# A change to a kernel

A Trainium2 kernel in raw Bass. Each change is traced through the code before it is run; then its result is given, and at the end why.

## The inputs

From the reference program:

~~~python
kernel_name = 'mk_hybrid_d1_jaxref_r4_891d67'
~~~

The reference program's inputs, by name, type and shape:

~~~text
L0_attn_a_x: float32 [8, 512, 256]
L0_attn_a_w_qkv: float32 [256, 3072]
L0_attn_a_w_out: float32 [1024, 256]
L0_attn_a_b_out: float32 [256]
L0_attn_b_w_aq: float32 [256, 8, 128]
L0_attn_b_w_ak: float32 [256, 8, 128]
L0_attn_b_w_av: float32 [256, 8, 128]
L0_attn_b_w_ao: float32 [8, 128, 256]
L0_ffn_norm_w: float32 [256]
L0_ffn_gate_w: float32 [8, 256]
L0_ffn_gate_b: float32 [8]
L0_ffn_mlp1_w: float32 [8, 512, 256]
L0_ffn_mlp1_b: float32 [8, 512]
L0_ffn_mlp2_w: float32 [8, 256, 256]
L0_ffn_mlp2_b: float32 [8, 256]
~~~

## The kernel

This version passes the check below. Parts that the changes do not touch are left out, as marked.

~~~python
from contextlib import ExitStack
import numpy as np
import concourse.bass as bass
from concourse import mybir
F32 = mybir.dt.float32
F32R = mybir.dt.float32r
I32 = mybir.dt.int32
U32 = mybir.dt.uint32
ALU = mybir.AluOpType
ACT = mybir.ActivationFunctionType
AX = mybir.AxisListType.X
NB, N, D = 8, 512, 256
# ... lines 13 to 37 left out
def program(nc, T):
# ... lines 39 to 43 left out
    with ctx:
# ... lines 45 to 75 left out
        M = sb("M", [128, TT, 2, E])
# ... lines 77 to 108 left out
        r_ms, r_rk, r_op, r_sl, r_c = (sem(n) for n in ("r_ms", "r_rk", "r_op", "r_sl", "r_c"))
# ... lines 110 to 115 left out
        class Phase:
            def __init__(self, s, nx):
# ... lines 118 to 128 left out
                self.v_top, self.v_w = sem("v_top" + s), sem("v_w" + s)
                self.p_rs = [sem("p_rs0" + s), sem("p_rs1" + s)]
                self.p_r2, self.p_xs = sem("p_r2" + s), sem("p_xs" + s)
                self.d_x = [sem(f"d_x{i}{s}") for i in range(nx)]
                self.d_h, self.d_r = sem("d_h" + s), sem("d_r" + s)
        def gate_buffers(b):
            return (b("st", [128, 2, TT, 6]), b("mv", [128, 2, TT, 2]), b("ve", [128, 2, TT]),
                    b("rstd", [128, 2, TT]), b("hh", [128, TT, D]), b("ss", [128, TT]),
                    b("r2", [128, TT]), b("lg", [128, TT, E]), b("v8", [128, TT, E]), b("i8", [128, TT, E], U32),
                    b("if8", [128, TT, E]), b("dv", [128, TT]))
        def top_two(e, q, piece, bt, lg, v8, i8, if8, dv):
            g0 = bt * TT
            if piece == 0:
                e.wait_ge(q.m_lg, bt + 1)
                if bt:
                    e.wait_ge(q.v_w, 3 * bt)
                e.tensor_tensor(lg[:], bank[7][:, 0:TT * E].rearrange("p (t k) -> p t k", k=E),
                                gb[:].rearrange("p (a k) -> p a k", a=1).broadcast_to([128, TT, E]),
                                ALU.add).then_inc(q.v_lg, 1)
            elif piece == 1:
                e.wait_ge(q.v_lg, bt + 1)
                for t in range(TT):
                    e.max(v8[:, t], lg[:, t]).then_inc(q.v_top, 1)
            elif piece == 2:
                e.wait_ge(q.v_top, 11 * bt + 4)
                for t in range(TT):
                    e.max_index(i8[:, t], v8[:, t], lg[:, t]).then_inc(q.v_top, 1)
            elif piece == 3:
                e.wait_ge(q.v_top, 11 * bt + 8)
                e.tensor_copy(if8[:], i8[:]).then_inc(q.v_top, 1)
                e.tensor_tensor(dv[:], v8[:, :, 1], v8[:, :, 0], ALU.subtract).then_inc(q.v_top, 1)
                io = cst[:, C_I8:C_I8 + E].rearrange("p (a k) -> p a k", a=1).broadcast_to([128, TT, E])
                e.wait_ge(q.v_top, 11 * bt + 9)
                e.tensor_tensor(M[:, :, 0], io, if8[:, :, 0:1].broadcast_to([128, TT, E]), ALU.is_equal)
                e.tensor_tensor(M[:, :, 1], io, if8[:, :, 1:2].broadcast_to([128, TT, E]),
                                ALU.is_equal).then_inc(q.v_top, 1)
            else:
                e.wait_ge(q.a_ev, bt + 1)
                e.tensor_scalar(w1[:, g0:g0 + TT], dv[:], 1.0, None, ALU.add).then_inc(q.v_w, 1)
                e.wait_ge(q.v_w, 3 * bt + 1)
                e.reciprocal(w1[:, g0:g0 + TT], w1[:, g0:g0 + TT]).then_inc(q.v_w, 1)
                e.wait_ge(q.v_w, 3 * bt + 2)
                e.tensor_tensor(w2[:, g0:g0 + TT], w1[:, g0:g0 + TT], dv[:], ALU.mult).then_inc(q.v_w, 1)
        def keep_warm(e, m, n):
            for _ in range(n):
                e.matmul(bank[5][:, 0:128], m, m, start=True, stop=True)
        def rank(e, ph, bt):
            s = NB * ph + bt
            o, m = bank[7], Ms[:, s % 2]
            e.wait_ge(r_ms, s + 1)
            e.matmul(o[:, 0:TT * E], cst[:, C_TRI:C_TRI + 128], m[:, 0:TT].rearrange("p t k -> p (t k)"), start=True, stop=False)
            if bt:
                e.wait_ge(r_c, s)
            e.matmul(o[:, 0:TT * E], ones[:], m[:, TT:TT + 1].broadcast_to([128, TT, E]), start=False, stop=False)
            for t in range(TT - 1):
                i = e.matmul(o[:, (t + 1) * E:TT * E], ones[:], m[:, t:t + 1].broadcast_to([128, TT - 1 - t, E]),
                             start=False, stop=t == TT - 2)
            i.then_inc(r_rk, 1)
        def route(e, q, ph, bt, piece):
            s = NB * ph + bt
            m = Ms[:, s % 2]
            if piece == 0:
                e.wait_ge(q.v_top, 11 * bt + 10)
                if s > 1:
                    e.wait_ge(r_rk, s - 1)
                if bt == 0:
                    e.tensor_copy(m[:, TT], cst[:, C_B8:C_B8 + E])
                e.tensor_tensor(m[:, 0:TT], M[:, :, 0], M[:, :, 1], ALU.add).then_inc(r_ms, 1)
            elif piece == 1:
                e.wait_ge(r_ms, s + 1)
                e.reduce_sum(Ms[:, (s + 1) % 2, TT], m.rearrange("p t k -> p k t"), AX).then_inc(r_c, 1)
            elif piece == 2:
                e.wait_ge(r_rk, s + 1)
                e.tensor_tensor(pr[:], M[:], bank[7][:, 0:TT * E].rearrange("p (t a k) -> p t a k", a=1, k=E).broadcast_to(
                    [128, TT, 2, E]), ALU.mult).then_inc(r_op, 1)
            elif piece == 3:
                e.wait_ge(r_op, 2 * s + 1)
                e.reduce_sum(dF[:], pr[:], AX).then_inc(r_op, 1)
            else:
                e.wait_ge(r_op, 2 * s + 2)
                if s:
                    e.wait_ge(d_sc, 128 * s)
                e.tensor_copy(dI[:], dF[:]).then_inc(r_sl, 1)
        def put_ids(e, ph, bt, n):
            s = NB * ph + bt
            t, j = divmod(n, 2)
            if n == 0:
                e.wait_ge(r_sl, s + 1)
            if s == 0 and n == 0:
                e.wait_ge(d_z, 32)
            if bt == K1 and n == 0:
                e.wait_ge(d_id, 32 * ph + 16)
            col = C_TOK + 2 * (bt * TT + t) + j
            e.indirect_dma_start(slotD[ph], bass.IndirectOffsetOnAxis(ap=dI[:, t, j:j + 1], axis=0), cst[:, col:col + 1],
                                 None).then_inc(d_sc, 16)
        Gs = []
        def gather(e, ph, q, a):
# ... lines 226 to 342 left out
        def attention_a():
# ... lines 344 to 350 left out
            with c:
# ... lines 352 to 368 left out
                sts, mvs, ves, rstds, hh, ss, r2, lg, v8, i8, if8, dv = gate_buffers(b)
# ... lines 370 to 389 left out
                def tensor(e):
# ... lines 391 to 521 left out
                    def gate_turn(bt, kc):
                        e.wait_ge(q.a_h, bt + 1)
                        if kc == 0:
                            e.wait_ge(q.v_x1, 2 * bt + 2)
                            if bt < NB - 1:
                                e.wait_ge(v_v, 8 * bt + 16)
                        else:
                            e.wait_ge(q.a_hT, 2 * bt + 1)
                        turn4(hh, kc, q.m_h)
                    def gate_logits(bt):
                        e.wait_ge(q.a_hT, 2 * bt + 2)
                        if bt == 0:
                            e.wait_ge(v_gw, 1)
                        for t in range(TT):
                            for kc in range(2):
                                i = e.matmul(bank[7][:, t * E:(t + 1) * E], hT[:, kc, t * 128:(t + 1) * 128],
                                             gw[:, kc], start=kc == 0, stop=kc == 1)
                        i.then_inc(q.m_lg, 1)
# ... lines 540 to 554 left out
                    for u in range(NU):
                        bt, p = divmod(u, 8)
                        nx = bt + 1 < NB
                        for hl in range(2):
# ... lines 559 to 574 left out
                            if p in (1, 2) and hl == 0 and nx:
# ... lines 576 to 591 left out
                            if p == 3 and bt and hl:
                                if bt == NB - 1:
                                    e.wait_ge(r_tab, 1)
                                gate_turn(bt - 1, 0)
                            if p == 4 and bt and hl == 0:
                                gate_turn(bt - 1, 1)
                        if p == 4 and bt:
                            gate_logits(bt - 1)
                        attend(u)
                    return outproj, gate_turn, gate_logits
                def scalar(e):
# ... lines 603 to 650 left out
                    def gate_in(bt):
                        e.wait_ge(q.v_xl, 4 * bt + 4)
                        e.wait_ge(q.p_r2, 5 * bt + 5)
                        if bt:
                            e.wait_ge(q.d_h, 16 * bt)
                            e.wait_ge(q.m_h, 2 * bt)
                        for t in range(TT):
                            i = e.activation(hh[:, t], xn[:, t], ACT.Copy, scale=r2[:, t:t + 1])
                        i.then_inc(q.a_h, 1)
                    def gate_high(bt, kc):
                        e.wait_ge(q.m_h, 2 * bt + kc + 1)
                        if kc == 0 and bt:
                            e.wait_ge(q.m_lg, bt)
                        if kc == 0 and bt == 0:
                            e.wait_ge(d_w1o, 32 * E)
                        e.copy(hT[:, kc], bank[7][:]).then_inc(q.a_hT, 1)
                    def ratio(bt):
                        e.wait_ge(q.v_top, 11 * bt + 10)
                        e.activation(dv[:], dv[:], ACT.Exp).then_inc(q.a_ev, 1)
# ... lines 670 to 685 left out
                    for u in range(NU):
                        bt, p = divmod(u, 8)
                        nx = bt + 1 < NB
                        for hl in range(2):
# ... lines 690 to 695 left out
                            if p == 3 and hl == 0 and bt:
                                gate_in(bt - 1)
# ... lines 698 to 704 left out
                            if p in (1, 2) and hl == 0 and nx:
                                x_high(bt + 1, p - 1)
                            if p == 3 and bt and hl:
                                gate_high(bt - 1, 0)
                            if p == 4 and bt and hl == 0:
                                gate_high(bt - 1, 1)
                        heads(u)
                    return gate_in, gate_high, ratio
                def vector(e):
# ... lines 714 to 741 left out
                    def x_low(bt, kc):
                        e.wait_ge(q.a_xT, turned(bt, kc))
                        e.tensor_tensor(xTl[:, bt % 2, kc], x_bank(bt, kc)[:], xTh[:, bt % 2, kc].bitcast(F32),
                                        ALU.subtract).then_inc(q.v_xT, 1)
# ... lines 746 to 796 left out
                    def between(u, s):
                        bt, p = divmod(u, 8)
                        at = 10 * p + s
                        if bt:
# ... lines 801 to 806 left out
                            elif at == 48:
                                top_two(e, q, 0, bt - 1, lg, v8, i8, if8, dv)
                            elif at == 49:
                                top_two(e, q, 1, bt - 1, lg, v8, i8, if8, dv)
                            elif at == 50:
                                top_two(e, q, 2, bt - 1, lg, v8, i8, if8, dv)
                            elif at == 51:
                                top_two(e, q, 3, bt - 1, lg, v8, i8, if8, dv)
                            elif at == 53:
                                top_two(e, q, 4, bt - 1, lg, v8, i8, if8, dv)
                            elif at == 54:
                                route(e, q, 0, bt - 1, 0)
                            elif at == 58:
                                route(e, q, 0, bt - 1, 1)
                            elif at in (60, 61, 62):
                                route(e, q, 0, bt - 1, at - 58)
# ... lines 823 to 856 left out
                    x_low(0, 0)
                    x_low(0, 1)
# ... lines 859 to 879 left out
                    for u in range(NU):
                        bt, p = divmod(u, 8)
                        nx = bt + 1 < NB
                        for hl in range(2):
# ... lines 884 to 893 left out
                            if p in (1, 2) and hl and nx:
                                x_low(bt + 1, p - 1)
# ... lines 896 to 910 left out
                    return residual, stats, gather_stats, normal, (lg, v8, i8, if8, dv)
                def gpsimd(e):
                    def deviation(w, bt):
                        e.wait_ge(q.v_st[w], 5 * bt + 5)
                        e.tensor_scalar(ves[:, w], mvs[:, w, :, 1], 1e-5, None, ALU.add).then_inc(q.p_rs[w], 1)
                        e.wait_ge(q.p_rs[w], 2 * bt + 1)
                        e.tensor_tensor(rstds[:, w], ves[:, w], mhalf[:], ALU.pow).then_inc(q.p_rs[w], 1)
# ... lines 918 to 957 left out
                    deviation(0, 0)
# ... lines 959 to 964 left out
                    for u in range(NU):
# ... lines 966 to 974 left out
                        if p == 1 and bt:
                            deviation(1, bt - 1)
                            mean_square(bt - 1)
                        if u == 0:
                            deviation(0, 1)
                        if p == 7 and bt + 2 < NB:
                            deviation(0, bt + 2)
# ... lines 982 to 991 left out
                    return deviation, mean_square, residual
# ... lines 993 to 1043 left out
        def attention_b(experts_finals, q_a):
# ... lines 1045 to 1052 left out
            with c:
# ... lines 1054 to 1071 left out
                sts, mvs, ves, rstds, hh, ss, r2, lg, v8, i8, if8, dv = gate_buffers(b)
# ... lines 1073 to 1085 left out
                def tensor(e):
# ... lines 1087 to 1207 left out
                    def gate_turn(bt, kc):
                        e.wait_ge(q.a_h, bt + 1)
                        if kc == 0:
                            e.wait_ge(q.v_x1, 2 * bt + 2)
                        else:
                            e.wait_ge(q.a_hT, 2 * bt + 1)
                        turn4(hh, kc, q.m_h)
                    def gate_logits(bt):
                        e.wait_ge(q.a_hT, 2 * bt + 2)
                        for t in range(TT):
                            for kc in range(2):
                                i = e.matmul(bank[7][:, t * E:(t + 1) * E], hT[:, kc, t * 128:(t + 1) * 128],
                                             gw[:, kc], start=kc == 0, stop=kc == 1)
                        i.then_inc(q.m_lg, 1)
                    experts_over(e)
                    keep_warm(e, ident, 30)
                    for t in range(TT):
                        e.wait_ge(q.v_xn, t + 1)
                        for kc in range(2):
                            i = e.transpose(bank[7 - 7 * kc][:, t * 128:(t + 1) * 128], xn[:, t, kc * 128:(kc + 1) * 128], ident)
                            if t == TT - 1:
                                i.then_inc(q.m_x, 1)
                    proj(0)
                    proj(1)
                    for t in (3, 2, 1, 0):
                        scores(0, t)
                    for u in range(NU):
                        bt, p = divmod(u, 8)
                        nx = bt + 1 < NB
                        if u + 1 < NU:
                            scores(u + 1, 3)
                            scores(u + 1, 2)
                            if p == 6 and bt:
                                e.wait_ge(q.v_xT, turned(min(bt + 1, NB - 1), 1))
                                e.wait_ge(q.v_lg, bt)
# ... lines 1243 to 1251 stand in the diff
                            scores(u + 1, 1)
                            scores(u + 1, 0)
                            turn_p(u, 2)
                        else:
                            for part in range(3):
                                turn_p(u, part)
                        if p == 0 and bt:
                            outproj(bt - 1, 0)
                        if u == 0:
                            proj(2)
                        if u + 3 < NU:
                            proj(u + 3)
                        if p == 0 and bt:
                            outproj(bt - 1, 1)
                        if p == 1 and bt == NB - 1:
                            e.wait_ge(q.v_x1, 2 * bt)
                            tally(e, 1, 0)
# ... lines 1269 to 1281 stand in the diff
                def scalar(e):
                    def x_high(bt, kc):
                        e.wait_ge(q.m_x, turned(bt, kc))
                        if bt:
                            e.wait_ge(q.m_qk, 16 * bt)
                            e.wait_ge(q.m_v, 8 * bt)
                        e.copy(xTh[:, kc], bank[7 - 7 * kc][:]).then_inc(q.a_xT, 1)
                    def high(u):
                        for j, H in enumerate((Qh, Kh)):
                            e.wait_ge(p_rf, 2 * u + j + 1)
                            if u > 1 and j == 0:
                                e.wait_ge(q.m_s, 3 * u - 3)
                            e.copy(H[:, u % 2], rf[:, j]).then_inc(q.a_q, 1)
                    def v_copy(g, t):
                        e.wait_ge(q.m_v, 4 * g + t + 1)
                        if g > 1 and t == 0:
                            e.wait_ge(q.m_o, 4 * g - 4)
                        e.copy(V[:, g % 2, t], bank[t % 2][:]).then_inc(a_v, 1)
                    def exps(u, half):
                        pb = u % 2
                        if half == 0:
                            e.wait_ge(q.v_mx, 4 * u + 4)
                            if u > 1:
                                e.wait_ge(q.v_rc, u - 1)
                        for t in (2 * half, 2 * half + 1):
                            ps = P[:, pb, OFF[t]:OFF[t] + (t + 1) * 128]
                            i = e.activation(ps, ps, ACT.Exp, bias=mn[:, pb, t:t + 1], scale=-1.0,
                                             accum_out=rs[:, pb, t:t + 1])
                        if half:
                            i.then_inc(q.a_exp, 1)
                    def scale(u):
# ... lines 1313 to 1330 left out
                    def gate_in(bt):
                        e.wait_ge(q.v_xl, 4 * bt + 4)
                        e.wait_ge(q.p_r2, 5 * bt + 5)
                        if bt:
                            e.wait_ge(q.d_h, 16 * bt)
                            e.wait_ge(q.m_h, 2 * bt)
                        for t in range(TT):
                            i = e.activation(hh[:, t], xl[:, t], ACT.Copy, scale=r2[:, t:t + 1])
                        i.then_inc(q.a_h, 1)
                    def gate_high(bt, kc):
                        e.wait_ge(q.m_h, 2 * bt + kc + 1)
                        if kc == 0 and bt:
                            e.wait_ge(q.m_lg, bt)
                        e.copy(hT[:, kc], bank[7][:]).then_inc(q.a_hT, 1)
                    def weigh(bt):
                        e.wait_ge(d_yg, 32 * bt)
                        for t in range(TT):
                            for j in range(2):
                                g = bt * TT + t
                                i = e.activation(yg[:, t, j], yg[:, t, j], ACT.Copy, scale=(w1, w2)[j][:, g:g + 1])
                        i.then_inc(a_yw, 1)
                    def ratio(bt):
                        e.wait_ge(q.v_top, 11 * bt + 10)
                        e.activation(dv[:], dv[:], ACT.Exp).then_inc(q.a_ev, 1)
                    experts_over(e)
                    x_high(0, 0)
                    x_high(0, 1)
                    for t in range(TT):
                        v_copy(0, t)
                    high(0)
                    exps(0, 0)
                    exps(0, 1)
                    high(1)
                    scale(0)
                    for u in range(NU):
                        bt, p = divmod(u, 8)
                        nx = bt + 1 < NB
                        copy_p(u, 0)
                        if p == 5 and nx:
# ... lines 1370 to 1377 stand in the diff
                        if u + 1 < NU:
                            exps(u + 1, 0)
                        if v:
                            v_copy((u + 3) // 4, 1)
                        if u + 1 < NU:
                            exps(u + 1, 1)
                        if v:
                            v_copy((u + 3) // 4, 2)
                            v_copy((u + 3) // 4, 3)
                        if u == 0:
# ... lines 1388 to 1404 stand in the diff
                def vector(e):
                    def combine(bt, n):
                        t, j = divmod(n, 2)
                        g, x = bt * TT + t, X[:, bt % 3, t]
                        if n == 0:
                            e.wait_ge(q.d_x[bt % 3], 16 * (bt // 3) + 16)
                        if bt == 0 and j == 0:
                            e.wait_ge(d_st[4 + t], 48)
                        elif n == 0:
                            e.wait_ge(d_yg, 32 * bt)
                        if j:
                            e.wait_ge(v_cb, 8 * bt + n)
                        e.scalar_tensor_tensor(x, yg[:, t, j], (w1, w2)[j][:, g:g + 1], x, ALU.mult,
                                               ALU.add).then_inc(v_cb, 1)
                    def stats(w, bt, t):
                        if bt == 0 and w == 0:
                            e.wait_ge(v_cb, 2 * t + 2)
                        elif t == 0 and w == 0:
                            if bt < 2:
                                e.wait_ge(v_cb, 8 * bt + 8)
                            else:
                                e.wait_ge(p_cb, 8 * bt - 8)
                        elif t == 0:
                            e.wait_ge(q.v_x1, 2 * bt + 2)
                        e.bn_stats(sts[:, w, t], X[:, bt % 3, t]).then_inc(q.v_st[w], 1)
                    def gather_stats(w, bt):
                        e.wait_ge(q.v_st[w], statistics(w, bt) - 1)
                        for t in range(TT):
                            i = e.bn_aggr(mvs[:, w, t], sts[:, w, t])
                        i.then_inc(q.v_st[w], 1)
                    def first(t):
# ... lines 1436 to 1451 left out
                    def x_low(bt, kc):
                        e.wait_ge(q.a_xT, turned(bt, kc))
                        e.tensor_tensor(xTl[:, kc], bank[7 - 7 * kc][:], xTh[:, kc].bitcast(F32),
                                        ALU.subtract).then_inc(q.v_xT, 1)
# ... lines 1456 to 1462 left out
                        e.tensor_tensor(r[:, 0], o[:], tab[:, 1], ALU.mult)
                        e.tensor_tensor(r[0:64, 1], o[64:128, :], tab[64:128, 2], ALU.mult)
                        e.tensor_tensor(r[64:128, 1], o[0:64, :], tab[0:64, 2], ALU.mult).then_inc(v_rp, 1)
                    def maxima(u, t):
                        pb, w = u % 2, (t + 1) * 128
                        e.wait_ge(q.m_s, 3 * u + min(4 - t, 3))
                        if u > 1 and t == 3:
                            e.wait_ge(q.m_t, 3 * u - 3)
                        e.tensor_tensor_reduce(out=P[:, pb, OFF[t]:OFF[t] + w], in0=score(u, t),
                                               in1=tab[:, 0, 512 - w:512], scale=-1.0 / 128, scalar=3e38, op0=ALU.add,
                                               op1=ALU.min, accum_out=mn[:, pb, t:t + 1]).then_inc(q.v_mx, 1)
                    def invert(u):
                        e.wait_ge(q.a_exp, u + 1)
                        if u > 1:
                            e.wait_ge(q.n_p, u - 1)
                        e.reciprocal(rc[:, u % 2], rs[:, u % 2]).then_inc(q.v_rc, 1)
                    def residual(bt, half):
                        e.wait_ge(q.m_y, 2 * bt + half + 1)
                        xh = X[:, bt % 3, 2 * half:2 * half + 2]
                        e.tensor_tensor(xh, bank[7][:].rearrange("p (t d) -> p t d", t=2), xh,
                                        ALU.add).then_inc(q.v_x1, 1)
                    AT_LIST = (12, 13, 14, 15, 16, 17, 18, 19, 20, 23, 24, 25, 26, 27, 28, 34)
                    def between(u, s):
                        bt, p = divmod(u, 8)
                        at = 7 * p + s
                        if bt:
                            if at in (5, 6):
                                stats(1, bt - 1, 2 * (at - 5))
                                stats(1, bt - 1, 2 * (at - 5) + 1)
                            elif at == 7:
                                gather_stats(1, bt - 1)
# ... lines 1494 to 1507 stand in the diff
                            elif at in (40, 41, 42, 43, 44, 45):
                                places(e, 1, 0, at - 40)
                        if bt + 2 < NB:
                            if at in (50, 51, 52, 53):
                                stats(0, bt + 2, at - 50)
                            elif at == 54:
                                gather_stats(0, bt + 2)
                        if bt and bt + 1 < NB and at in (2, 3):
                            normal(0, bt + 1, 2 * (at - 2))
                            normal(0, bt + 1, 2 * (at - 2) + 1)
                        if bt == 0:
                            if 3 <= at < 11:
                                combine(1, at - 3)
                            elif at in (11, 12):
                                stats(0, 1, 2 * (at - 11))
                                stats(0, 1, 2 * (at - 11) + 1)
                            elif at == 13:
                                gather_stats(0, 1)
                            elif at in (17, 18):
                                normal(0, 1, 2 * (at - 17))
                                normal(0, 1, 2 * (at - 17) + 1)
                    experts_over(e)
                    first(0)
                    first(1)
                    normal(0, 0, 0)
                    first(2)
                    normal(0, 0, 1)
                    first(3)
                    normal(0, 0, 2)
                    normal(0, 0, 3)
                    x_low(0, 0)
                    x_low(0, 1)
                    for u in range(2):
                        rope(u, 0)
                        rope(u, 1)
                    for t in (3, 2, 1, 0):
                        maxima(0, t)
                    invert(0)
                    for u in range(NU):
                        bt, p = divmod(u, 8)
                        nx = bt + 1 < NB
# ... lines 1549 to 1556 stand in the diff
                            residual(bt - 1, 0)
                        if u == 0:
                            rope(2, 0)
                            rope(2, 1)
                        v = (u + 3) % 4 == 0
                        if u + 1 < NU and (v or u + 3 >= NU):
                            invert(u + 1)
                        if u + 3 < NU:
                            rope(u + 3, 0)
                            if not v:
                                invert(u + 1)
                            rope(u + 3, 1)
                        if p == 0 and bt:
# ... lines 1570 to 1577 stand in the diff
                        e.wait_ge(q.v_st[w], statistics(w, bt))
                        e.tensor_scalar(ves[:, w], mvs[:, w, :, 1], 1e-5, None, ALU.add).then_inc(q.p_rs[w], 1)
                        e.wait_ge(q.p_rs[w], deviations(w, bt) - 1)
                        e.tensor_tensor(rstds[:, w], ves[:, w], mhalf[:], ALU.pow).then_inc(q.p_rs[w], 1)
                    def first_deviation(t):
                        e.wait_ge(q.v_st[0], 2 * t + 2)
                        e.tensor_scalar(ves[:, 0, t:t + 1], mvs[:, 0, t, 1:2], 1e-5, None, ALU.add).then_inc(q.p_rs[0], 1)
                        e.wait_ge(q.p_rs[0], 2 * t + 1)
                        e.tensor_tensor(rstds[:, 0, t:t + 1], ves[:, 0, t:t + 1], mhalf[:, 0:1], ALU.pow).then_inc(q.p_rs[0], 1)
                    def mean_square(bt):
                        e.wait_ge(q.p_rs[1], deviations(1, bt))
                        e.tensor_tensor(ss[:], mvs[:, 1, :, 1], rstds[:, 1], ALU.mult).then_inc(q.p_r2, 1)
                        e.wait_ge(q.p_r2, 5 * bt + 1)
                        e.tensor_tensor(ss[:], ss[:], rstds[:, 1], ALU.mult).then_inc(q.p_r2, 1)
                        e.wait_ge(q.p_r2, 5 * bt + 2)
                        e.tensor_scalar(ss[:], ss[:], EPS, None, ALU.add).then_inc(q.p_r2, 1)
                        if bt:
                            e.wait_ge(q.a_h, bt)
                        e.wait_ge(q.p_r2, 5 * bt + 3)
                        e.tensor_tensor(r2[:], ss[:], mhalf[:], ALU.pow).then_inc(q.p_r2, 2)
                    def residual(bt):
                        e.wait_ge(q.a_h, bt + 1)
                        e.tensor_tensor(xl[:], X[:, bt % 3], xl[:], ALU.add).then_inc(q.p_xs, 1)
                    def combine(bt):
                        e.wait_ge(q.d_x[bt % 3], 16 * (bt // 3) + 16)
                        e.wait_ge(a_yw, bt - 1)
                        for j in range(2):
                            for t in range(TT):
                                x = X[:, bt % 3, t]
                                if j:
                                    e.wait_ge(p_cb, 8 * (bt - 2) + t + 1)
                                e.tensor_tensor(x, x, yg[:, t, j], ALU.add).then_inc(p_cb, 1)
                    def rope(u, j):
                        e.wait_ge(v_rp, 2 * u + j + 1)
                        if u:
                            e.wait_ge(q.a_q, 2 * (u - 1) + j + 1)
                            e.wait_ge(p_lo, 2 * (u - 1) + j + 1)
                        e.tensor_tensor(rf[:, j], rp[:, j, 0], rp[:, j, 1], ALU.add).then_inc(p_rf, 1)
                    def low(u):
                        for j, (H, L) in enumerate(((Qh, Ql), (Kh, Kl))):
                            e.wait_ge(q.a_q, 2 * u + j + 1)
                            if u > 1 and j == 0:
                                e.wait_ge(q.m_s, 3 * u - 3)
                            e.tensor_tensor(L[:, u % 2], rf[:, j], H[:, u % 2].bitcast(F32), ALU.subtract).then_inc(p_lo, 1)
                    experts_over(e)
                    for t in range(TT):
                        first_deviation(t)
                    rope(0, 0)
                    rope(0, 1)
                    low(0)
                    rope(1, 0)
                    rope(1, 1)
                    low(1)
                    for u in range(NU):
# ... lines 1632 to 1639 stand in the diff
                            low(2)
                        if p == 2 and bt == 0:
                            deviation(0, 1)
                        if p == 1 and bt:
                            deviation(1, bt - 1)
                            mean_square(bt - 1)
                        if p == 5 and bt + 2 < NB:
                            combine(bt + 2)
                        if u + 3 < NU:
                            rope(u + 3, 0)
                            rope(u + 3, 1)
                        if p == 3 and bt:
                            residual(bt - 1)
# ... lines 1653 to 1658 stand in the diff
                        if p == 0 and bt > 1:
                            for n in range(4, 8):
                                put_ids(e, 1, bt - 2, n)
                    return deviation, mean_square, residual
                def fetch(e, bt):
                    if bt == 0:
                        for t in range(TT):
                            for j in range(2):
                                e.dma_start(yg[:, t, j], chosen(0, j, 0)[:, t]).then_inc(d_st[4 + t], 16)
                        return
                    if bt < 3:
                        e.wait_ge(v_cb, 8 * bt)
                    else:
                        e.wait_ge(p_cb, 8 * bt - 16)
                    for j in range(2):
                        e.dma_start(yg[:, :, j], chosen(0, j, bt)).then_inc(d_yg, 16)
                def fetch_x(e, bt):
                    if bt > 2:
                        e.wait_ge(q.p_xs, bt - 2)
                    e.dma_start(X[:, bt % 3], rDv[0][bt]).then_inc(q.d_x[bt % 3], 16)
                def sync(e):
                    def store(bt):
                        e.wait_ge(q.a_h, bt + 1)
                        e.dma_start(hDv[1][bt], hh[:]).then_inc(q.d_h, 16)
                        e.wait_ge(q.p_xs, bt + 1)
                        e.dma_start(rDv[1][bt], xl[:]).then_inc(q.d_r, 16)
                    e.wait_ge(q_a.m_y, 2 * NB)
                    e.wait_ge(q_a.p_xs, NB)
                    e.wait_ge(q_a.d_r, 16 * NB)
                    for bt in range(3):
                        fetch_x(e, bt)
# ... lines 1690 to 1710 left out
        def experts(ph, q):
# ... lines 1712 to 1717 left out
            with c:
# ... lines 1719 to 1752 left out
                def tensor(e, late):
                    outproj, gate_turn, gate_logits = late
# ... lines 1755 to 1815 left out
                    for a in range(NS):
# ... lines 1817 to 1824 left out
                        elif a == 7:
                            gate_turn(BL, 0)
                        elif a == 8:
                            gate_turn(BL, 1)
                        elif a == 9:
                            gate_logits(BL)
# ... lines 1831 to 1838 left out
                def scalar(e, late):
                    gate_in, gate_high, ratio = late
# ... lines 1841 to 1878 left out
                    for a in range(NS):
# ... lines 1880 to 1887 left out
                        if a == 4:
                            gate_in(BL)
                        elif a == 7:
                            gate_high(BL, 0)
                        elif a == 8:
                            gate_high(BL, 1)
# ... lines 1894 to 1903 left out
                def vector(e, late):
                    residual, stats, gather_stats, normal, top = late
                    def x_low(a):
                        k = a % 2
                        src = bank[2][:, 0:256].rearrange("p (a b) -> p a b", a=2)
                        e.wait_ge(a_fx, T0 + a + 1)
                        e.tensor_tensor(XTl[:, k], src, XTh[:, k].bitcast(F32), ALU.subtract).then_inc(v_fx, 1)
# ... lines 1911 to 1929 left out
                    def behind(a):
# ... lines 1931 to 1939 left out
                        elif a in (9, 10, 11, 12):
                            top_two(e, q, a - 9, BL, *top)
                        elif a == 13:
                            route(e, q, ph, BL, 0)
                        elif a == 14:
                            top_two(e, q, 4, BL, *top)
                            route(e, q, ph, BL, 1)
                        elif a == 15:
                            route(e, q, ph, BL, 2)
                        elif a == 16:
                            route(e, q, ph, BL, 3)
                            route(e, q, ph, BL, 4)
# ... lines 1952 to 1959 left out
                    x_low(0)
                    x_low(1)
# ... lines 1962 to 1964 left out
                    x_low(2)
                    for a in range(NS):
                        if a % 4 == 2 and a > 17 and a // 4 <= 15 and not last:
                            split(a // 4 - 4)
                        if a + 3 < NS:
                            x_low(a + 3)
# ... lines 1971 to 1985 left out
                def gpsimd(e, late):
                    deviation, mean_square, residual = late
# ... lines 1988 to 1996 left out
                    for a in range(NS):
# ... lines 1998 to 2003 left out
                        if a == 2:
                            deviation(1, BL)
# ... lines 2006 to 2172 left out
~~~

## The check

Each version is built for the chip and then run in the instruction-level simulator with its race detector on. The run must end, and the outputs must be finite and agree with the reference within bounds. A version can fail by a data race, a semaphore race, a deadlock, NaN or inf, wrong values, a read of memory that it has not written, or a refusal by the build. The simulator fills memory that was never written with NaN and refuses most reads of bytes that still belong to an earlier tile.

## Change 1, to the kernel above

~~~diff
--- before.py
+++ after.py
@@ -188,7 +188,7 @@
             s = NB * ph + bt
             m = Ms[:, s % 2]
             if piece == 0:
-                e.wait_ge(q.v_top, 11 * bt + 10)
+                e.wait_ge(q.v_top, 11 * bt + 11)
                 if s > 1:
                     e.wait_ge(r_rk, s - 1)
                 if bt == 0:
@@ -1243,9 +1243,9 @@
                                 if bt == NB - 1:
                                     e.wait_ge(r_st, 9)
                                 rank(e, 1, bt - 1)
+                            if p == 3 and bt:
+                                gate_turn(bt - 1, 1)
                             turn_p(u, 0)
-                            if p == 4 and bt:
-                                gate_logits(bt - 1)
                             if p == 5 and nx:
                                 xpose(bt + 1, 1)
                             turn_p(u, 1)
@@ -1269,13 +1269,13 @@
                         if p == 5 and bt == NB - 1:
                             e.wait_ge(q.v_lg, bt)
                             pick(e, 1, 0)
-                        if p == 3 and bt:
+                        if p == 2 and bt:
                             if bt == NB - 1:
                                 e.wait_ge(r_tab, steps(1, 0) + 1)
                             gate_turn(bt - 1, 0)
+                        if p == 3 and bt:
+                            gate_logits(bt - 1)
                         attend(u)
-                        if p == 3 and bt:
-                            gate_turn(bt - 1, 1)
                         if p == 4 and nx:
                             xpose(bt + 1, 0)
                     return outproj, gate_turn, gate_logits
@@ -1370,8 +1370,12 @@
                             x_high(bt + 1, 1)
                         copy_p(u, 1)
                         copy_p(u, 2)
+                        if p == 3 and bt:
+                            gate_high(bt - 1, 1)
                         if u and u + 2 < NU:
                             high(u + 2)
+                        if p == 0 and bt and bt + 2 < NB:
+                            weigh(bt + 2)
                         v = u + 3 < NU and (u + 3) % 4 == 0
                         if v:
                             v_copy((u + 3) // 4, 0)
@@ -1388,17 +1392,15 @@
                             high(2)
                         if u + 1 < NU:
                             scale(u + 1)
-                        if p == 4 and bt:
+                        if p == 5 and bt:
                             ratio(bt - 1)
+                        if p == 1 and bt:
+                            gate_in(bt - 1)
                         if p == 2 and bt:
-                            gate_in(bt - 1)
-                        if p == 3 and bt:
                             gate_high(bt - 1, 0)
-                        if p == 1 and bt + 2 < NB:
-                            weigh(bt + 2)
+                        if p == 1 and bt == 0:
+                            weigh(2)
                         heads(u)
-                        if p == 3 and bt:
-                            gate_high(bt - 1, 1)
                         if p == 4 and nx:
                             x_high(bt + 1, 0)
                     return gate_in, gate_high, ratio
@@ -1494,14 +1496,20 @@
                             elif at in (10, 11):
                                 normal(1, bt - 1, 2 * (at - 10))
                                 normal(1, bt - 1, 2 * (at - 10) + 1)
-                            elif at in (29, 30, 31, 32, 33):
-                                top_two(e, q, at - 29, bt - 1, lg, v8, i8, if8, dv)
-                            elif at == 37:
+                            elif at == 29:
+                                top_two(e, q, 0, bt - 1, lg, v8, i8, if8, dv)
+                            elif at == 39:
+                                for n in (1, 2, 3):
+                                    top_two(e, q, n, bt - 1, lg, v8, i8, if8, dv)
                                 route(e, q, 1, bt - 1, 0)
+                                route(e, q, 1, bt - 1, 1)
                             elif at == 40:
-                                route(e, q, 1, bt - 1, 1)
-                            elif at in (46, 47, 48):
-                                route(e, q, 1, bt - 1, at - 44)
+                                top_two(e, q, 4, bt - 1, lg, v8, i8, if8, dv)
+                            elif at == 46:
+                                route(e, q, 1, bt - 1, 2)
+                                route(e, q, 1, bt - 1, 3)
+                            elif at == 53:
+                                route(e, q, 1, bt - 1, 4)
                         if bt == NB - 1:
                             if at in AT_LIST:
                                 listing(e, 1, 0, AT_LIST.index(at))
@@ -1549,8 +1557,8 @@
                         if u + 1 < NU:
                             for t in (3, 2, 1, 0):
                                 maxima(u + 1, t)
-                                if p == 5 and nx and t == 2:
-                                    x_low(bt + 1, 1)
+                                if p == 5 and nx and t in (2, 0):
+                                    x_low(bt + 1, 1 - t // 2)
                                 between(u, 3 - t)
                         between(u, 4)
                         if p == 0 and bt:
@@ -1570,8 +1578,6 @@
                             residual(bt - 1, 1)
                         between(u, 5)
                         between(u, 6)
-                        if p == 4 and nx:
-                            x_low(bt + 1, 0)
                     return residual, stats, gather_stats, normal, (lg, v8, i8, if8, dv)
                 def gpsimd(e):
                     def deviation(w, bt):
@@ -1632,8 +1638,6 @@
                         bt, p = divmod(u, 8)
                         if u and u + 2 < NU:
                             low(u + 2)
-                        if p == 0 and bt and bt + 1 < NB:
-                            deviation(0, bt + 1)
                         if u == 0:
                             rope(2, 0)
                             rope(2, 1)
@@ -1653,6 +1657,8 @@
                         if u == NU - 1:
                             for a in range(4):
                                 gather(e, 1, q, a)
+                        if p == 7 and bt + 2 < NB:
+                            deviation(0, bt + 2)
                         if p == 7 and bt and bt + 1 < NB:
                             for n in range(4):
                                 put_ids(e, 1, bt - 1, n)
~~~

### Trace

**1. The hunks.**
- `route` piece 0: the `v_top` wait rises from 11bt+10 to 11bt+11, in both phases.
- Tensor B: `gate_turn(.,1)` goes before `turn_p(u,0)` at p=3, `gate_turn(.,0)` to p=2, `gate_logits` to p=3 (bank 7, `m_h`, `m_lg`).
- Scalar B: `gate_in` to p=1, `gate_high(.,0)` to p=2, `gate_high(.,1)` to mid p=3, `ratio` to p=5, `weigh(bt+2)` to p=0 (`weigh(2)` stays at p=1).
- Vector B: top-two pieces at 29, 39, 40; route pieces at 39, 46, 53.
- Vector B: both `x_low(bt+1,.)` now inside p=5.
- Pool B: `deviation(0,bt+1)` at p=0 becomes `deviation(0,bt+2)` at p=7.

**2. Can `v_top` reach 11bt+11 before route 0?** Piece 1 gives 4, piece 2 gives 4, piece 3 gives one each for `if8`, `dv` and the second `M`: 11. For bt=0 the values run 4, 8, 9, 10, 11. Phase A runs piece 3 at 51 and route 0 at 54. The experts run piece 3 at a=12 and route 0 at a=13. Phase B runs both at 39, in order. The wait now covers the `M` writes that the add reads next, which the Trainium skill says an unsynchronised Vector neighbour could read stale.

**3. Route 0 and 1 side by side.** Piece 1 waits `r_ms, s + 1`, so it sees the sum. It writes `Ms[(s+1)%2, TT]`, read by rank s-1. Is that rank finished? Piece 0 asks only for `r_rk >= s-1`, but piece 2 of step s-1 already waited `r_rk >= s` on this same queue. At s=9: rank 8 reads `Ms[0]`, route 2 of s=8 waited `r_rk >= 9`, then route 1 of s=9 writes `Ms[0,TT]`. Ordered.

**4. The gate chain, bt=1, then bt=7.** `gate_in(0)` at u=9 follows `scale(10)`. It needs `v_xl` 4 (normal at 10, 11, which are s=3, 4 of p=1) and `p_r2` 5. Pool runs `deviation(1,0)` and `mean_square(0)` at p=1 after `low(11)`, which needs `high(11)`; that comes before `gate_in`. `scale(10)` needs `invert(10)`, after s=4 on Vector. No loop.
At u=10 Tensor does `gate_turn(0,0)` before `attend`, with `a_h >= 1` and `v_x1 >= 2`. Scalar does `gate_high(0,0)` before `heads`, which needs that attend.
At u=11 `gate_turn(0,1)` waits `a_hT >= 1`, so bank 7 has been read. Scalar reaches `gate_high(0,1)` after `copy_p(u,2)`; the `turn_p` parts it needs follow the turn on Tensor without waiting for it. `gate_logits(0)` waits `a_hT >= 2`. Piece 0 at 29 (p=4, s=1) waits `m_lg >= 1`. Every bank 7 handover here has its semaphore.

**5. bt=7 in the same chain.** `tally(e, 1, 0)` is at p=1 and `gate_turn(6,0)` waits `r_tab, steps(1,0)+1` at p=2. Vector can run listings 12 through 20 by the end of p=2 without `attend(58)`: scores and projections for it are issued earlier. If the awaited increment came only at 23 or later, Vector's `maxima` of p=3 would need scores behind the waiting turn, a hang. The threshold is one more than `steps(1,0)`, which reads as the listing's first step, at 12 (p=1, s=5). The body of `listing` is left out, so this is a residual risk, not a finding.

**6. `ratio` and piece 4.** `ratio` at p=5 waits 11bt'+10, supplied at 39 (s=4). Vector then waits `a_ev` at 40 (s=5). Does Scalar need Vector work beyond s=5 first? It needs `invert(u+1)`: at p=5, u+3 is a multiple of 4, so invert follows between(u,4) directly. The V copies need `x_low(bt+1,1)`, at t=0. QK projection and `rope(u+3)` also stand before s=5. The chain runs forward.

**7. `x_low` and bank 7.** `1 - t // 2` gives kc=0 at t=2 and kc=1 at t=0, the order of the `v_xT` counts. kc=0 now reads bank 7 during p=5. Next Tensor writer of bank 7: `rank` at p=6, behind `wait_ge(q.v_xT, turned(min(bt + 1, NB - 1), 1))`; `pick` exists only at bt=7, where nx is false. For bt=0 there is no rank, and the next printed writer is `outproj(0,0)` at u=8. Queue order alone would not protect Vector's read; `proj` must wait for the low halves it consumes at u=5, before that, but its body is left out.
kc=1 reads bank 0 later, after `maxima(u+1,0)`. A `scores` or `turn_p` writing bank 0 and waiting for `v_xT` would hang. `m_s` counts three score groups; their banks are left out. No printed line places them on bank 0, which the V and x turns use.

**8. `xpose(bt+1,0)` at p=4.** It overwrites the logits in bank 7. Piece 0 stays at 29, and logits come earlier than before; any guard is inside the omitted body and its terms, `v_lg` included, are reached no later.

**9. Late routing.** Piece 2 at 46 (p=6, s=4) needs `rank`, issued before `scores(u+1,1)`, so `maxima` at s=3 comes after it. Rank needs `r_ms` from 39, `r_c` from 39 and, at bt=7, `r_st` 9 from places at 40 to 45; piece 4 at 40 does not depend on rank. Piece 3 waits `r_op` 2s+1. Piece 4 at 53 waits `d_sc >= 128*s`: for bt=2, s=9, 128·9 needs both halves of `put_ids` for s=8, the second issued at p=0. Pool's `put_ids` at p=7 waits `r_sl`, given at s=4 of p=7. Nothing circular.

**10. `deviation(0,bt+2)`.** bt = 0..5 covers 2..7, as 1..6 with bt+1 did. `gather_stats(0,bt+2)` is at 54, s=5 of p=7. Pool waits there after its own `rope(u+3)`, so Vector's earlier rope is not held back. Does it overwrite `rstds[:,0]` too early? `normal(0,bt+1)` read it at p=0, and the gather's `v_st` increment lies after that on Vector's queue. `normal(0,bt+2)` at the next p=0 has its value sooner.

**11. `weigh`.** `weigh(3)` at u=8 needs `d_yg` 96; `fetch(3)` waits `p_cb >= 8`, `combine(2)` at u=5, which needs `a_yw >= 1` from `weigh(2)` at u=1. At bt=5, `weigh(7)` needs `combine(6)` from bt=4. `combine(bt+2)` wants `a_yw >= bt+1`: the count is 1 + bt. Where sync issues `fetch` is left out, though weigh still precedes `gate_in` as before. The weights it scales by, at g=(bt+2)·4, are overwritten only by piece 4 of that later bt, behind `a_ev`, which follows the weigh on Scalar.

**12. Weighing.** No printed line fails. The riskiest new access is the bank 7 read by `x_low(bt+1,0)` in p=5, closed for bt>0 by the `v_xT` wait before `rank`. Left over are possible hangs in unseen bodies (`listing`, bank 0 users, sync's order). The forecast is a pass, with deadlock as the nearest alternative.

Verdict before the run: it passes the check (chance of passing: 80 in 100).

### Result

The version passed the check. It also gave the right result on a Trainium2 chip.

## Why change 1 passed

A near version failed with a data race:

~~~text
RaceCondition: Single-core race (core 0)
READ(M) without proper synchronization with prior op WRITE(M) which is DVE instruction #2757, but this READ is only synchronized with DVE instructions through #2756.
Prior Instruction I-31191 : DVE TensorTensor wait:S[v_topb]>=9 out=[dt.float32@M_set:[[64, 128], [16, 4], [1, 8]]] in=[dt.float32@cst_set+321:[[466, 128], [0, 4], [1, 8]], dt.float32@if8_1_set:[[32, 128], [8, 4], [0, 8]]] op=AluOpType.is_equal 
Current Instruction I-31196 : DVE TensorTensor out=[dt.float32@Ms_set:[[80, 128], [1, 32]]] in=[dt.float32@M_set:[[64, 128], [16, 4], [1, 8]], dt.float32@M_set+8:[[64, 128], [16, 4], [1, 8]]] op=AluOpType.add  update:S[r_ms]++1
~~~

From that version to this one:

~~~diff
--- before.py
+++ after.py
@@ -189,5 +189,5 @@
             m = Ms[:, s % 2]
             if piece == 0:
-                e.wait_ge(q.v_top, 11 * bt + 10)
+                e.wait_ge(q.v_top, 11 * bt + 11)
                 if s > 1:
                     e.wait_ge(r_rk, s - 1)
~~~

The place where this change could most easily have broken is `at == 39`, where top-two pieces 1, 2 and 3 and route pieces 0 and 1 now follow each other on Vector. Route piece 0 adds `M[:, :, 0]` and `M[:, :, 1]`, which piece 3 has just written.

Piece 3 ends a block at `v_top` 11·bt+11: four from `e.max`, four from `e.max_index`, one from the `if8` copy, one from `dv`, one from the second `is_equal`. Only the wait `11 * bt + 11` covers that last write.

The near version differs in that one line, `11 * bt + 10`, which `dv` already meets. Its message shows the result: I-31191 waits `S[v_topb]>=9` and writes `M`; I-31196 reads `M` and `M_set+8`, updates `r_ms`, and is "only synchronized with DVE instructions through #2756" while the write is #2757. The rule is in the message and in the Trainium skill's page on VectorE: consecutive Vector instructions do not make a read-after-write safe without a semaphore.

In the kernel before the change the same 10 stood, but in phase B piece 4 (at 33) came between top-two piece 3 (32) and route piece 0 (37). It waited on `a_ev` and its own `v_w` steps; likely the `v_w` waits covered the `M` write. In the experts route piece 0 (`a == 13`) stands before piece 4 (`a == 14`), so what covered the write there is in lines not printed.

The trace in hindsight. The forecast was right. Step 2 decided it: it counted 11 increments and said the wait "now covers the `M` writes that the add reads next", the near version's fault. Step 10 is inexact for bt=0, where `normal(0, 1)` reads `rstds` at 17 and 18 (p=2), not at p=0, which is still before the gather at 54. Steps 5, 7, 8 and 11 rested partly on left-out lines (`listing`, the bank 0 users, `xpose`'s body, the order of `fetch`); the pass settles for the simulator, and the correct chip run for that run, that none of these hangs or gives wrong values here. Step 2 did not say why 10 sufficed before.

To carry over. When a change moves a Vector block directly behind the block that writes its operand, recount the producer's increments and check that the wait reaches the last write, since Vector queue order does not make the read safe.
